# A change to a kernel

A Trainium2 kernel in raw Bass. Each change is traced through the code before it is run; then its result is given, and at the end why.

## The inputs

The reference program's inputs, by name, type and shape:

~~~text
L0_attn_x: float32 [4, 1024, 256]
L0_attn_miu_x: float32 [1, 1, 256]
L0_attn_lam: float32 [5, 1, 1, 256]
L0_attn_A: float32 [256, 160]
L0_attn_Bp: float32 [5, 32, 256]
L0_attn_td_miu: float32 [1, 1, 256]
L0_attn_tdA: float32 [256, 64]
L0_attn_tdB: float32 [64, 256]
L0_attn_u: float32 [4, 64]
L0_attn_Wk: float32 [256, 256]
L0_attn_Wv: float32 [256, 256]
L0_attn_Wr: float32 [256, 256]
L0_attn_Wo: float32 [256, 256]
L0_attn_Wg1: float32 [256, 160]
L0_attn_Wg2: float32 [160, 256]
L0_attn_gamma: float32 [256]
L0_attn_beta: float32 [256]
L0_ffn_Wr: float32 [256, 8]
L0_ffn_br: float32 [8]
L0_ffn_W1: float32 [8, 256, 512]
L0_ffn_b1: float32 [8, 512]
L0_ffn_W2: float32 [8, 512, 256]
L0_ffn_b2: float32 [8, 256]
~~~

## The kernel

This version passes the check below. Parts that the changes do not touch are left out, as marked.

~~~python
from contextlib import ExitStack
import numpy as np
import concourse.bass as bass
from concourse import mybir
F32 = mybir.dt.float32
F32R = mybir.dt.float32r
I32 = mybir.dt.int32
U32 = mybir.dt.uint32
ALU = mybir.AluOpType
ACT = mybir.ActivationFunctionType
AX = mybir.AxisListType
P = 128
# ... lines 13 to 76 left out
def program(nc, io):
    with ExitStack() as ctx:
# ... lines 79 to 96 left out
        S = sb("S", [P, 2, UB * CC, P])
# ... lines 98 to 105 left out
        expert = sb("expert", [1, FT], I32)
# ... lines 107 to 111 left out
        R, K = (RK[:, 2 * COLS * k:2 * COLS * (k + 1)].rearrange("p (u c b n) -> p u c b n", u=2, c=CC, b=UB) for k in range(2))
# ... lines 113 to 146 left out
        s = {n: ctx.enter_context(nc.semaphore("s_" + n)) for n in (
            "cv cn c1 c2 w x0 x1 x2 x3 x4 x5 x6 x7 xk ck0 ck1 ck2 z_pool omx bn ag ve rs nm xna xnd xnp tr tc sc ws lg xx hm h hi lo "
            "four hg hf hc cx ls lgc lgt bst cst wvc ew1 ew2 "
            "step exp cnt cnb bw slot att ohp inv back srow drow ex "
# ... lines 151 to 183 left out
        before = w1s[:, 1, 1, :]
# ... lines 185 to 260 left out
        def tensor_program(pe):
            def ln_transpose(j):
# ... lines 263 to 267 left out
                elif j > 1:
# ... lines 269 to 287 left out
            def first_codes():
                pe.wait_ge(s["xx"], 1)
                pe.wait_ge(s["four"], 1)
                for g in range(NS):
                    if g == 2:
                        pe.wait_ge(s["tc"], NJ - 1)
                    elif g == 4:
# ... lines 295 to 342 left out
            def table(g):
                pe.wait_ge(s["att"], 3)
                pe.wait_ge(s["h"], NCH)
                pe.wait_ge(s["ohp"], g + 1)
                for t in range(8 * g, 8 * g + 8):
                    i1 = pe.matmul(FA[:, 0:2 * FT], at_row[:, t, :], at_tile[:, t, :], start=(t == 0), stop=(t == NT - 1))
                i1.then_inc(s["inv"])
            def mixed(u, c, n):
                q = seq(u, c)
                if n == 0:
                    if u:
                        pe.wait_ge(s["cr1"], CRN * (c + 1))
                    elif c:
# ... lines 356 to 363 left out
                elif n == 1:
                    if q:
                        pe.wait_ge(s["tg"], q)
                elif n == 2:
                    pe.wait_ge(s["m"], nth(u, c, 1))
                elif n == 3:
# ... lines 370 to 530 left out
                i1.then_inc(s["sm"])
            def gate_up(u, c):
                q = seq(u, c)
                pe.wait_ge(s["tg"], q + 1)
                pe.wait_ge(s[f"gr{u}"], GRN * (c + 1))
                if not q:
                    pe.wait_ge(s["gx"], 2)
                if c < NCH - 1:
                    pe.wait_ge(s["S_new"], q + 1)
                else:
                    pe.wait_ge(s["o"], q)
                for b in range(UB):
                    pe.matmul(BB[:, b * C:(b + 1) * C], tg[:, u, b * P:(b + 1) * P], wg2[:, :], start=(b == 0), stop=False)
                for b in range(UB):
                    i1 = pe.matmul(BB[:, b * C:(b + 1) * C], tgx[:, u, b * P:(b + 1) * P], wg2x[:, :], start=False, stop=(b == UB - 1))
                i1.then_inc(s["gg"])
            def gated_back(u, c):
                pe.wait_ge(s["z"], seq(u, c) + 1)
                for b in range(UB):
                    for cc in range(CC):
                        i1 = pe.transpose(Y[:, b * C + cc * P:b * C + (cc + 1) * P], z[:, b, cc * P:(cc + 1) * P], ident)
                i1.then_inc(s["zt"])
            def output(u, c):
                pe.wait_ge(s["zc"], seq(u, c) + 1)
                for b in range(UB):
                    for cc in range(CC):
                        i1 = pe.matmul(BB[:, b * C:(b + 1) * C], zT[:, b, cc * P:(cc + 1) * P], wo[:, cc, :], start=(cc == 0), stop=(cc == 1))
                i1.then_inc(s["om"])
            number = {}
            def tokens(f):
                pe.wait_ge(s[f"xs{f % 2}"], 16 * (f // 2 + 1))
                if f == 0:
                    pe.wait_ge(s["ex"], 1)
                    pe.wait_ge(s["back"], 1)
                else:
                    pe.wait_ge(s["fh"], f)
                for cc in range(CC):
                    i1 = pe.transpose(FA[:, cc * P:(cc + 1) * P], xs[:, f % 2, cc * P:(cc + 1) * P], ident)
                i1.then_inc(s["fxt"])
                number[f] = pe.value_load(expert[0:1, f:f + 1], min_val=0, max_val=E - 1)
            def hidden(f):
                pe.wait_ge(s["fx"], f + 1)
                if f:
                    pe.wait_ge(s["fy"], f)
                pe.wait_ge(s["fw"], f + 1)
                for k in range(HC):
                    for cc in range(CC):
                        i1 = pe.matmul(FB[:, k * P:(k + 1) * P], w1s[:, cc, k, :], xsT[:, cc, :], start=(cc == 0), stop=(cc == 1))
                i1.then_inc(s["fhm"])
            def down(f):
                pe.wait_ge(s["fh"], f + 1)
                if f == 0:
                    pe.wait_ge(s["ew2"], 128)
                for k in range(HC):
                    i1 = pe.matmul(FB[:, 0:C], hsT[:, k, :], w2[:, bass.ds(number[f] * (HC * C) + k * C, C)], start=(k == 0), stop=(k == HC - 1))
                i1.then_inc(s["fym"])
            def half(h):
                u, c = h % 2, h // 2
                fa, fb, fc = tiles_of(h)
                v = other(u, c)
                mixed(u, c + 1, 0)
# ... lines 592 to 597 stand in the diff
                    tokens(fa)
                    mixed(u, c + 1, 1)
                    key_back(u, c)
                    hidden(fa)
                    decay_down(u, c + 1)
                    state(u, c)
                mixed(u, c + 1, 2)
                read_out(u, c, 0)
                read_out(u, c, 1)
                decay_up(u, c + 1)
                if short(h):
                    state(u, c)
                first_levels(*v)
                if fa is not None:
                    down(fa)
                key(u, c + 1)
                if fb is not None:
                    tokens(fb)
                mixed(u, c + 1, 3)
                gate_up(u, c)
                value(u, c + 1)
                if fb is not None:
                    hidden(fb)
                middle_levels(*v)
                mixed(u, c + 1, 4)
                if fb is not None:
                    down(fb)
                if fc is not None:
                    tokens(fc)
                receptance(u, c + 1)
                if fc is not None:
                    hidden(fc)
                last_levels(*v)
                gated_back(u, c)
                gate_down(u, c + 1)
                if not short(h + 1):
                    output(u, c)
                if fc is not None:
                    down(fc)
            for j in range(NJ):
                ln_transpose(j)
                if j:
                    ln_logits(j - 1)
            first_codes()
            ln_logits(NJ - 1)
            codes(0)
            mixed(0, 0, 0)
            mixed(0, 0, 1)
            logits_back()
            pe.wait_ge(s["w"], 208)
            decay_down(0, 0)
            mixed(0, 0, 2)
            codes_of_tokens(0)
            decay_up(0, 0)
            codes_of_tokens(1)
            key(0, 0)
            mixed(0, 0, 3)
            codes_of_tokens(2, 3, 4)
            pe.wait_ge(s["wvc"], 1)
            value(0, 0)
            totals_back()
            mixed(0, 0, 4)
            receptance(0, 0)
            counts()
            mixed(1, 0, 0)
            codes(2)
            gate_down(0, 0)
            pe.wait_ge(s["ls"], 1)
            pe.wait_ge(s["step"], 6)
            first_levels(0, 0)
            mixed(1, 0, 1)
            codes(3)
            decay_down(1, 0)
            mixed(1, 0, 2)
            decay_up(1, 0)
            middle_levels(0, 0)
            key(1, 0)
            codes(4)
            mixed(1, 0, 3)
            value(1, 0)
            last_levels(0, 0)
            mixed(1, 0, 4)
            receptance(1, 0)
            codes(5)
            gate_down(1, 0)
            mixed(0, 1, 0)
            first_levels(1, 0)
            mixed(0, 1, 1)
            key_back(0, 0)
            codes(6)
            decay_down(0, 1)
            state(0, 0)
            mixed(0, 1, 2)
            read_out(0, 0, 0)
            read_out(0, 0, 1)
            codes(7)
            decay_up(0, 1)
            table(0)
            key(0, 1)
            mixed(0, 1, 3)
            table(1)
            middle_levels(1, 0)
            gate_up(0, 0)
            value(0, 1)
# ... lines 702 to 708 stand in the diff
            for h in range(1, NU - 2):
                half(h)
            c = NCH - 1
            first_levels(1, c)
            tokens(LAST[0])
            read_out(0, c, 0)
            read_out(0, c, 1)
            hidden(LAST[0])
            gate_up(0, c)
            middle_levels(1, c)
            down(LAST[0])
            tokens(LAST[1])
            hidden(LAST[1])
            last_levels(1, c)
            gated_back(0, c)
            down(LAST[1])
            tokens(LAST[2])
            read_out(1, c, 0)
            read_out(1, c, 1)
            output(0, c)
            hidden(LAST[2])
            gate_up(1, c)
            down(LAST[2])
            gated_back(1, c)
            output(1, c)
        def vector_program(dve):
            def moments(j):
                st, mv, rs, nm = moments_of(j)
                dve.wait_ge(s[f"x{j}"], 16)
                for t in range(4):
                    i1 = dve.bn_stats(st[:, t, :], xall[:, 4 * j + t, :])
                i1.then_inc(s["bn"])
                dve.wait_ge(s["bn"], j + 1)
                if j > 1:
                    dve.wait_ge(s["xna"], j - 1)
                    dve.wait_ge(s["xnp"], j - 1)
                for t in range(4):
                    i1 = dve.bn_aggr(mv[:, t, :], st[:, t, :])
                i1.then_inc(s["ag"])
                dve.wait_ge(s["ag"], j + 1)
                dve.tensor_scalar(rs, mv[:, :, 1], EPS_LN, None, ALU.add).then_inc(s["ve"])
            def normalise(j):
                st, mv, rs, nm = moments_of(j)
                dve.wait_ge(s["rs"], j + 1)
                dve.scalar_tensor_tensor(nm, mv[:, :, 0], -1.0, rs, ALU.mult, ALU.mult).then_inc(s["nm"])
                dve.tensor_scalar(xtok[:, 4 * j + 2, :], xall[:, 4 * j + 2, :], mv[:, 2, 0:1], rs[:, 2:3], ALU.subtract, ALU.mult).then_inc(s["xnd"])
            def shifted(c):
                for cc in range(CC):
                    dve.wait_ge(s["sc"], CC * (2 + STRIPS.index(c)) + cc + 1)
                    i1 = dve.scalar_tensor_tensor(codes_in(c, cc), tokens_of(c, cc, 0), cvec(MX, cc), codes_in(c, cc), ALU.mult, ALU.add)
                i1.then_inc(s["xx"])
            def shifted_half(u):
                for cc in range(CC):
                    dve.wait_ge(s["sc"], CC * u + cc + 1)
                    for b in range(UB):
                        own = half_of(codes_in(0, cc), u)[:, :, b, :]
                        i1 = dve.scalar_tensor_tensor(own, half_of(tokens_of(0, cc, 0), u)[:, :, b, :], cvec(MX, cc), own, ALU.mult, ALU.add)
                i1.then_inc(s["xx"])
            def first_low():
                for k, (b, at, step, s0, n) in enumerate(first_strips()):
                    dve.wait_ge(s["hc"], k + 1)
# ... lines 770 to 803 left out
            ex, oh, pre = (area(n) for n in range(3))
# ... lines 805 to 811 left out
            def less_maximum():
                dve.wait_ge(s["ls"], 1)
                step(1, dve.tensor_reduce(m1, Lg, AX.X, ALU.max))
                dve.tensor_tensor(ex, Lg, bcast(m1, E), ALU.subtract).then_inc(s["step"])
            def probabilities():
                dve.wait_ge(s["exp"], 1)
                step(3, dve.tensor_reduce(m1, ex, AX.X, ALU.add))
                dve.reciprocal(m1, m1).then_inc(s["step"])
            def largest():
                dve.wait_ge(s["step"], 4)
                dve.tensor_tensor(ex, ex, bcast(m1, E), ALU.mult).then_inc(s["ve"])
                dve.wait_ge(s["ve"], NJ + 1)
                dve.tensor_reduce(prob[:, :], ex, AX.X, ALU.max).then_inc(s["ve"])
                dve.wait_ge(s["ve"], NJ + 2)
                dve.tensor_tensor(oh, ex, bcast(prob[:, :], E), ALU.is_equal).then_inc(s["ve"])
# ... lines 827 to 864 left out
            def at_rows(g):
                iota = rout[:, IOTA:IOTA + P].rearrange("p (o n) -> p o n", o=1).broadcast_to([P, 8, P])
                dve.tensor_tensor(at_row[:, 8 * g:8 * g + 8, :], iota, bcast(placef[:, 1, 8 * g:8 * g + 8], P), ALU.is_equal).then_inc(s["ohp"])
            def table():
                dve.wait_ge(s["inv"], 4)
                dve.tensor_copy(of_row[:, :, :], FA[:, 0:2 * FT].rearrange("p (x f) -> p f x", x=2)).then_inc(s["back"])
            def rows_of_tiles():
                dve.wait_ge(s["back"], 1)
                dve.tensor_copy(src_row[:, :], of_row[:, :, 0]).then_inc(s["srow"])
                dve.scalar_tensor_tensor(spare[:, :], of_row[:, :, 0], 0.0, con[:, SPARE:SPARE + 1].broadcast_to([P, FT]), ALU.is_equal, ALU.mult).then_inc(s["drow"])
                dve.wait_ge(s["drow"], 1)
                dve.scalar_tensor_tensor(dst_row[:, :], of_row[:, :, 0], -1.0, spare[:, :], ALU.add, ALU.add).then_inc(s["drow"])
            def experts_of_tiles():
                tno = rout[0:1, TILE_NO:TILE_NO + FT * (E - 1)].rearrange("p (j e) -> p j e", e=E - 1)
                w2c = flat(res[0:1, 1, :, :])[:, 0:FT * (E - 1)].rearrange("p (j e) -> p j e", e=E - 1)
                ef = small[0:1, 0:FT]
                dve.wait_ge(s["slot"], 1)
                step(15, dve.tensor_tensor(w2c, tno, en[0:1, 0:E - 1].rearrange("p (o e) -> p o e", o=1).broadcast_to([1, FT, E - 1]), ALU.is_ge))
                step(16, dve.tensor_reduce(ef, w2c, AX.X, ALU.add))
                dve.tensor_copy(expert[:, :], ef).then_inc(s["ex"])
            def mixed(u, c, n):
# ... lines 886 to 891 left out
                elif n == 1:
                    if q:
                        dve.wait_ge(s["gm"], q)
                elif n == 2:
                    if q:
                        dve.wait_ge(s["vm"], q)
                elif n == 3:
# ... lines 899 to 918 left out
            def level(u, c, li):
# ... lines 920 to 925 left out
                elif q:
# ... lines 927 to 960 left out
                dve.tensor_tensor(k2, k2, bcast(tt[:, :, 1], B), ALU.mult)
                dve.tensor_tensor(totals(u, 2 * B), tt[:, :, 0], tt[:, :, 1], ALU.mult).then_inc(s["gr"])
            def levels(u, c, *of):
                for li in of:
                    level(u, c, li)
            def decay_state(u, c):
                q = seq(u, c)
                dve.wait_ge(s["y"], q + 1)
                dve.wait_ge(s["gr"], NGROW * (q + 1))
                tot_ = D[:, u, CHUNK_TOT:CHUNK_TOT + CC * UB]
                for h in range(H2):
                    rows = slice(HEAD * h, HEAD * (h + 1))
                    Sh = S[rows, u, :, HEAD * h:HEAD * (h + 1)].rearrange("p (b c) i -> p c b i", b=UB)
                    for cc in range(CC):
                        i1 = dve.tensor_tensor(Sh[:, cc], Sh[:, cc], bcast(tot_[rows, cc * UB:(cc + 1) * UB], HEAD), ALU.mult)
                i1.then_inc(s["S_dec"])
            def add_state(u, c):
                q = seq(u, c)
                dve.wait_ge(s["sm"], q + 1)
                dve.wait_ge(s["S_dec"], q + 1)
                for h in range(H2):
                    rows = slice(HEAD * h, HEAD * (h + 1))
                    Sh = S[rows, u, :, HEAD * h:HEAD * (h + 1)]
                    i1 = dve.tensor_tensor(Sh, Sh, heads(BB[rows, 0:UB * CC * HEAD]), ALU.add)
                i1.then_inc(s["S_new"])
            def variance(u, c):
                q = seq(u, c)
                dve.wait_ge(s["sq"], q + 1)
                dve.tensor_reduce(gv, heads(squared(u, c)), AX.X, ALU.add).then_inc(s["va"])
                dve.wait_ge(s["va"], q + 1)
                dve.tensor_scalar(gv, gv, 1.0 / HEAD, EPS_GN, ALU.mult, ALU.add).then_inc(s["gv"])
            def normed(u, c):
                q = seq(u, c)
                dve.wait_ge(s["gy"], q + 1)
                if c < NCH - 1:
                    dve.wait_ge(s["sm"], q + 1)
                dve.tensor_tensor(heads(flat(yn)), heads(Y[:, :]), bcast(gy, HEAD), ALU.mult).then_inc(s["yg"])
            def affine(u, c):
                q = seq(u, c)
                dve.wait_ge(s["yg"], q + 1)
                dve.tensor_tensor(yn[:, :, :], yn[:, :, :], gab[:, 0:1, :].broadcast_to([P, UB, C]), ALU.mult).then_inc(s["ym"])
                dve.wait_ge(s["ym"], q + 1)
                dve.tensor_tensor(yn[:, :, :], yn[:, :, :], gab[:, 1:2, :].broadcast_to([P, UB, C]), ALU.add).then_inc(s["yb"])
            def gated(u, c):
                q = seq(u, c)
                dve.wait_ge(s["gg"], q + 1)
                dve.wait_ge(s["yb"], q + 1)
                dve.tensor_tensor(flat(z), flat(yn), BB[:, :], ALU.mult).then_inc(s["z"])
            def gate_terms(u, c):
                dve.wait_ge(s["th"], seq(u, c) + 1)
                dve.tensor_tensor(ghl[:, u, 1, :].bitcast(F32R), tg[:, u, UN:UN + QT], ghl[:, u, 0, :], ALU.subtract).then_inc(s["tx"])
            def expert_out(f):
                dve.wait_ge(s["fym"], f + 1)
                dve.wait_ge(s["bp"], f + 1)
                if f > 1:
                    dve.wait_ge(s[f"ys{f % 2}"], 16 * (f // 2))
                dve.scalar_tensor_tensor(ys[:, f % 2, :], FB[:, 0:C], of_row[:, f, 1:2], b2t[:, f % 2, :], ALU.mult, ALU.add).then_inc(s["fy"])
            def half(h):
                u, c = h % 2, h // 2
                fa, fb, fc = tiles_of(h)
                v = other(u, c)
# ... lines 1022 to 1029 stand in the diff
                add_state(u, c)
                grow(*v, 1)
                levels(*v, 0)
                if fa is not None:
                    expert_out(fa)
                grow(*v, 2)
                key(u, c + 1)
                levels(*v, 1)
                variance(u, c)
                mixed(u, c + 1, 3)
                grow(*v, 4)
                added(u, c + 1, 3)
                normed(u, c)
                affine(u, c)
                grow(*v, 8)
                mixed(u, c + 1, 4)
                grow(*v, 16)
                if fb is not None:
                    expert_out(fb)
                levels(*v, 2, 3, 4)
                grow(*v, 32)
                added(u, c + 1, 4)
                gated(u, c)
                grow(*v, 64)
                levels(*v, 5, 6)
                if fc is not None:
                    expert_out(fc)
            dve.wait_ge(s["z_pool"], 1)
            dve.wait_ge(s["cv"], 16)
            dve.tensor_scalar(omx, vec[:, MX:MX + CC], -1.0, 1.0, ALU.mult, ALU.add).then_inc(s["omx"])
            moments(0)
            moments(1)
            for j in range(NJ):
                normalise(j)
                if j + 2 < NJ:
                    moments(j + 2)
            weights()
            shifted_half(0)
            centred()
            shifted_half(1)
            first_low()
            mixed(0, 0, 0)
            added(0, 0, 0)
            mixed(0, 0, 1)
            added(0, 0, 1)
            mixed(0, 0, 2)
            low_codes(0)
            added(0, 0, 2)
            logits()
            less_maximum()
            key(0, 0)
            probabilities()
            mixed(0, 0, 3)
            largest()
            added(0, 0, 3)
            low_codes(1)
            shifted(2)
            mixed(0, 0, 4)
            added(0, 0, 4)
            mixed(1, 0, 0)
            added(1, 0, 0)
            tiles_of_experts()
            low_codes(2)
            shifted(3)
            grow(0, 0, 1)
            dve.wait_ge(s["z_pool"], 3)
            levels(0, 0, 0)
            levels(0, 0, 1)
            grow(0, 0, 2)
            mixed(1, 0, 1)
            added(1, 0, 1)
            mixed(1, 0, 2)
            grow(0, 0, 4)
            low_codes(3)
            shifted(4)
            grow(0, 0, 8)
            added(1, 0, 2)
            levels(0, 0, 2, 3)
            grow(0, 0, 16)
            key(1, 0)
            levels(0, 0, 4)
            grow(0, 0, 32)
            mixed(1, 0, 3)
            added(1, 0, 3)
            low_codes(4)
            shifted(5)
            mixed(1, 0, 4)
            added(1, 0, 4)
            places()
            gate_terms(0, 0)
            grow(0, 0, 64)
            levels(0, 0, 5, 6)
            slots()
            low_codes(5)
            mixed(0, 1, 0)
            shifted(6)
            added(0, 1, 0)
            gate_terms(1, 0)
            mixed(0, 1, 1)
            shifted(7)
            added(0, 1, 1)
            mixed(0, 1, 2)
            places_of_tiles()
            low_codes(6)
            at_rows(0)
            at_rows(1)
            grow(1, 0, 1)
            low_codes(7)
            levels(1, 0, 0)
            levels(1, 0, 1)
            grow(1, 0, 2)
            added(0, 1, 2)
            decay_state(0, 0)
            grow(1, 0, 4)
# ... lines 1144 to 1153 stand in the diff
            affine(0, 0)
            added(0, 1, 4)
            gated(0, 0)
            levels(1, 0, 2, 3)
# ... lines 1158 to 1166 stand in the diff
                half(h)
            c = NCH - 1
            gate_terms(1, c)
            grow(1, c, 1)
            levels(1, c, 0, 1)
            grow(1, c, 2)
            grow(1, c, 4)
            variance(0, c)
            grow(1, c, 8)
            normed(0, c)
            levels(1, c, 2, 3)
            expert_out(LAST[0])
            grow(1, c, 16)
            levels(1, c, 4)
            grow(1, c, 32)
            affine(0, c)
            gated(0, c)
            grow(1, c, 64)
            levels(1, c, 5, 6)
            expert_out(LAST[1])
            variance(1, c)
            normed(1, c)
            affine(1, c)
            gated(1, c)
            expert_out(LAST[2])
        def scalar_program(act):
            def normalise(j):
                st, mv, rs, nm = moments_of(j)
                act.wait_ge(s["nm"], j + 1)
                for t in range(2):
                    i1 = act.activation(xtok[:, 4 * j + t, :], xall[:, 4 * j + t, :], ACT.Identity, bias=nm[:, t:t + 1], scale=rs[:, t:t + 1])
                i1.then_inc(s["xna"])
            def columns(j):
                act.wait_ge(s["tr"], j + 1)
                for cc in range(CC):
                    i1 = act.activation(xrow(j, 1)[:, cc, :], pair_of(j)[cc][:, :], ACT.Copy)
                i1.then_inc(s["tc"])
            def scaled(c):
                if c > 1:
                    act.wait_ge(s["hm"], c - 1)
                else:
                    act.wait_ge(s["xnd"], NJ)
                    act.wait_ge(s["xnp"], NJ)
                for cc in range(CC):
                    act.activation(codes_in(c, cc), tokens_of(c, cc, 1), ACT.Copy, scale=omx[:, cc:cc + 1]).then_inc(s["sc"])
            def scaled_half(u):
                act.wait_ge(s["tc"], NJ - 1 + u)
                act.wait_ge(s["xna"], NJ - 1)
                act.wait_ge(s["xnd"], NJ - 1)
                act.wait_ge(s["xnp"], NJ - 1)
                for cc in range(CC):
                    act.activation(half_of(codes_in(0, cc), u), half_of(tokens_of(0, cc, 1), u), ACT.Copy, scale=omx[:, cc:cc + 1]).then_inc(s["sc"])
            def weights_of_tokens(n):
                k, cc = n % 2, n // 2
                act.wait_ge(s["xna"], 2)
                act.wait_ge(s["xnd"], 2)
                act.wait_ge(s["xnp"], 2)
                act.activation(wAs[:, k, cc, :], wA[:, cc, :], ACT.Copy, scale=omx[:, cc:cc + 1] if k else cvec(MX, cc)).then_inc(s["ws"])
            def four_copies():
                act.wait_ge(s["c1"], 48)
                act.activation(wA4.rearrange("p a (o n) -> p a o n", n=LORA),
                               wA.rearrange("p c (g o n) -> p (c g) o n", g=NS, o=1).broadcast_to([P, CC * NS, 4, LORA]), ACT.Copy).then_inc(s["four"])
# ... lines 1229 to 1256 left out
            def exponentials():
                ex = flat(res[:, 0, :, :])[:, 0:256]
                act.wait_ge(s["step"], 2)
                act.activation(ex, ex, ACT.Exp).then_inc(s["exp"])
# ... lines 1261 to 1342 left out
                act.activation(squared(u, c), Y[:, :], ACT.Square).then_inc(s["sq"])
            def gated_back(u, c):
                act.wait_ge(s["zt"], seq(u, c) + 1)
                act.activation(flat(zT), Y[:, :], ACT.Copy).then_inc(s["zc"])
            def out(u, c):
                q = seq(u, c)
                act.wait_ge(s["om"], q + 1)
                if c:
                    act.wait_ge(s[f"st{u}"], 16 * c)
                act.activation(flat(res[:, u, :, :]), BB[:, :], ACT.Copy).then_inc(s["o"])
            def last_bias(f):
                act.wait_ge(s[f"b2{f % 2}"], 16 * (f // 2 + 1))
                if f == 0:
                    act.wait_ge(s["back"], 1)
                act.activation(b2t[:, f % 2, :], b2t[:, f % 2, :], ACT.Copy, scale=of_row[:, f, 1:2]).then_inc(s["bp"])
            def first_bias():
                act.wait_ge(s["ex"], 1)
                e = act.value_load(expert[0:1, 0:1], min_val=0, max_val=E - 1)
                act.dma_start(b2t[:, 0, :], io["b2"][bass.ds(e * C, C)].partition_broadcast(P)).then_inc(s["b20"], 16)
            number = {}
            def tokens(f):
                act.wait_ge(s["fxt"], f + 1)
                if f:
                    act.wait_ge(s["fhm"], f)
                act.activation(xsT[:, :, :].rearrange("p c n -> p (c n)"), FA[:, 0:C], ACT.Copy).then_inc(s["fx"])
                number[f] = act.value_load(expert[0:1, f:f + 1], min_val=0, max_val=E - 1)
            def weights(f):
                if f:
                    act.wait_ge(s["fhm"], f)
                else:
                    act.wait_ge(s["ew1"], 144)
                    act.wait_ge(s["ex"], 1)
                n = act.value_load(expert[0:1, f:f + 1], min_val=0, max_val=E - 1)
                act.activation(w1s[:, :, :, :].rearrange("p c k n -> p (c k n)"), w1[:, bass.ds(n * (CC * HID), CC * HID)], ACT.Copy).then_inc(s["fw"])
            def rectified(f):
                act.wait_ge(s["fhm"], f + 1)
                if f:
                    act.wait_ge(s["fym"], f)
                for k in range(HC):
                    i1 = act.activation(hsT[:, k, :], FB[:, k * P:(k + 1) * P], ACT.Relu, bias=b1c[:, bass.ds(number[f] * HC + k, 1)])
                i1.then_inc(s["fh"])
            def half(h):
                u, c = h % 2, h // 2
                fa, fb, fc = tiles_of(h)
                v = other(u, c)
                if short(h):
                    spread(u, c)
                    out((h - 1) % 2, (h - 1) // 2)
                    decay_down(u, c + 1)
                    key_back(u, c)
                else:
                    tokens(fa)
                    spread(u, c)
                    last_bias(fa)
                    key_back(u, c)
                    rectified(fa)
                    decay_down(u, c + 1)
                bonus(*v)
                if fa is not None:
                    weights(fa + 1)
                squares(u, c)
# ... lines 1404 to 1409 stand in the diff
                    last_bias(fb)
                saved(*v, 4)
                value(u, c + 1)
                if fb is not None:
                    rectified(fb)
                    weights(fb + 1)
                saved(*v, 16)
                if fc is not None:
                    tokens(fc)
                saved(*v, 32)
                if fc is not None:
                    last_bias(fc)
                receptance(u, c + 1)
                if fc is not None:
                    rectified(fc)
                gated_back(u, c)
                block(*v)
                if h == NU - 3:
                    bonus(u, c + 1)
                gate_down(u, c + 1)
                if h == NU - 3:
                    spread(*v)
                if fc is not None:
                    weights(fc + 1)
                if not short(h + 1):
                    out(u, c)
            act.dma_start(vec[:, :], io["vec"]).then_inc(s["cv"], 16)
            act.dma_start(con[:, :], io["con"]).then_inc(s["cn"], 16)
            for dst, src in ((wrt, io["Wr"].rearrange("(c p) n -> p c n", p=P)),
                             (wA, io["A"].rearrange("(c p) n -> p c n", p=P)), (brr[:, :], io["br"].partition_broadcast(P))):
                act.dma_start(dst, src).then_inc(s["c1"], 16)
            act.wait_ge(s["z_pool"], 1)
            act.activation(small[:, 60:61], mhalf, ACT.Identity)
            act.wait_ge(s["omx"], 1)
            for j in range(NJ):
                normalise(j)
                if j:
                    columns(j - 1)
                else:
                    four_copies()
                if 3 <= j < 3 + 2 * CC:
                    weights_of_tokens(j - 3)
            scaled_half(0)
            columns(NJ - 1)
            scaled_half(1)
            first_codes()
            logits_kept()
            codes(0)
            act.wait_ge(s["w"], 208)
            decay_down(0, 0)
            decay(0, 0)
            exponentials()
            codes(1)
            scaled(2)
            value(0, 0)
            totals_kept()
            receptance(0, 0)
            counted()
            bonus(0, 0)
            codes(2)
            scaled(3)
            gate_down(0, 0)
            saved(0, 0, 2)
            saved(0, 0, 4)
            codes(3)
            decay_down(1, 0)
            scaled(4)
            decay(1, 0)
            saved(0, 0, 16)
            saved(0, 0, 32)
            codes(4)
            scaled(5)
            value(1, 0)
            act.wait_ge(s["z_pool"], 4)
            block(0, 0)
            receptance(1, 0)
            bonus(1, 0)
            codes(5)
            scaled(6)
            gate_down(1, 0)
            spread(0, 0)
            key_back(0, 0)
            scaled(7)
            codes(6)
            decay_down(0, 1)
            squares(0, 0)
            codes(7)
            decay(0, 1)
            saved(1, 0, 2)
            saved(1, 0, 4)
            saved(1, 0, 16)
            value(0, 1)
            receptance(0, 1)
            gated_back(0, 0)
            saved(1, 0, 32)
# ... lines 1505 to 1511 stand in the diff
            tokens(LAST[0])
            last_bias(LAST[0])
            saved(1, c, 2)
            saved(1, c, 4)
            squares(0, c)
            rectified(LAST[0])
            weights(LAST[1])
            saved(1, c, 16)
            tokens(LAST[1])
            last_bias(LAST[1])
            saved(1, c, 32)
            rectified(LAST[1])
            block(1, c)
            gated_back(0, c)
            spread(1, c)
            weights(LAST[2])
            tokens(LAST[2])
            last_bias(LAST[2])
            squares(1, c)
            out(0, c)
            rectified(LAST[2])
            gated_back(1, c)
            out(1, c)
        def gpsimd_program(pool):
            def inverse_deviation(j):
                rs = moments_of(j)[2]
                pool.wait_ge(s["ve"], j + 1)
                pool.tensor_tensor(rs, rs, mhalf[:, 0:1].broadcast_to([P, 4]), ALU.pow).then_inc(s["rs"])
            def normalise(j):
                st, mv, rs, nm = moments_of(j)
                pool.wait_ge(s["rs"], j + 1)
                pool.tensor_scalar(xtok[:, 4 * j + 3, :], xall[:, 4 * j + 3, :], mv[:, 3, 0:1], rs[:, 3:4], ALU.subtract, ALU.mult).then_inc(s["xnp"])
            def difference(u, c):
                q = seq(u, c)
                if q:
                    pool.wait_ge(s["m"], 5 * q)
                else:
                    pool.wait_ge(s["tc"], 3)
                if q == 1:
                    pool.wait_ge(s["tc"], NJ - 1)
                elif c == NCH // 2:
                    pool.wait_ge(s["tc"], NJ)
                pool.tensor_tensor(ba[:, :, :, :], xunit(u, c, 0), xunit(u, c, 1), ALU.subtract).then_inc(s["ba"])
            def deviation(u, c):
                pool.wait_ge(s["gv"], seq(u, c) + 1)
                pool.tensor_tensor(gy, gv, mhalf[:, 0:1].broadcast_to([P, UB * GROUPS]), ALU.pow).then_inc(s["gy"])
            def tokens(f):
                if f == 0:
                    pool.wait_ge(s["srow"], 1)
                    pool.wait_ge(s["xk"], 16 * (NJ + 1))
                if f > 1:
                    pool.wait_ge(s["fxt"], f - 1)
                pool.indirect_dma_start(xs[:, f % 2, :], None, xn_d, bass.IndirectOffsetOnAxis(src_row[:, f:f + 1], 0)).then_inc(s[f"xs{f % 2}"], 16)
            landed = [("out", 16 * (NCH + 1))]
            def after_last_sum(name, count):
                pool.wait_ge(s[landed[-1][0]], landed[-1][1])
                landed.append((name, count))
            def expert_rows(f):
                if f == 0:
                    pool.wait_ge(s["drow"], 2)
                pool.wait_ge(s["fy"], f + 1)
# ... lines 1573 to 1606 left out
            pool.memset(AP_[:, :, :, :, :], 0.0).then_inc(s["z_pool"])
            pool.memset(aT, 0.0).then_inc(s["z_pool"])
            for j in range(NJ):
                inverse_deviation(j)
                normalise(j)
            pool.memset(aT1, 0.0).then_inc(s["z_pool"])
            difference(0, 0)
            difference(1, 0)
            difference(0, 1)
            deviation(0, 0)
            difference(1, 1)
            tokens(0)
            tokens(1)
            for h in range(1, NU - 2):
                half(h)
            c = NCH - 1
            attention_rows(1, c - 1)
            deviation(0, c)
            tokens(LAST[2])
            expert_rows(LAST[0])
            expert_rows(LAST[1])
            deviation(1, c)
            attention_rows(0, c)
            expert_rows(LAST[2])
            attention_rows(1, c)
        def sync_program(sp):
            def load(j):
                sp.dma_start(xall[:, 4 * j:4 * j + 4, :], xdr[j, :, :, :]).then_inc(s[f"x{j}"], 16)
            def keep_codes(c):
                sp.wait_ge(s["hi"], c + 1)
                sp.wait_ge(s["lo"], c + 1)
                for t in range(NB):
                    sp.dma_start(kept(c, t), codes_hl[c % 3][LORA * t:LORA * (t + 1), :, :, :].rearrange("p x i n -> p x (i n)")).then_inc(s[f"ck{c % 3}"], 16)
            def codes(u, c):
                q = seq(u, c)
                if c:
                    sp.wait_ge(s["mm"], nth(u, c - 1, 4))
                src = cd_d[2 * LORA * c:2 * LORA * (c + 1), :].rearrange("r (s b n) -> r s b n", s=NS, b=NB)
                for k in range(2):
                    sp.dma_start(cd[2 * LORA * k:2 * LORA * (k + 1), u, :, :].rearrange("r s (b n) -> r s b n", b=UB),
                                 src[:, :, UB * u:UB * (u + 1), :]).then_inc(s[f"cr{u}"], 16)
            def keep_gate(u, c):
                sp.wait_ge(s["th"], seq(u, c) + 1)
                sp.wait_ge(s["tx"], seq(u, c) + 1)
                if c:
                    sp.wait_ge(s[f"gr{u}"], GRN * c)
                own = gd_d[2 * LORA * u:2 * LORA * (u + 1), :]
                for t in range(4):
                    sp.dma_start(own[:, QT * t:QT * (t + 1)].rearrange("(x r) n -> r x n", x=2), ghl[LORA * t:LORA * (t + 1), u, :, :]).then_inc(s[f"gd{u}"], 16)
            def gate(u, c):
                sp.wait_ge(s[f"gd{u}"], GDN * (c + 1))
                if c:
                    sp.wait_ge(s["gg"], seq(u, c) - 1)
                for k in range(2):
                    sp.dma_start(tgx[2 * LORA * k:2 * LORA * (k + 1), u, :].bitcast(F32), gd_d[2 * LORA * u:2 * LORA * (u + 1), :]).then_inc(s[f"gr{u}"], 16)
            def out_is_x(k):
                if k < NCH:
                    at = slice(NB * P * k, NB * P * (k + 1))
                    sp.dma_start(io["out"][at, :], io["x"][at, :]).then_inc(s["out"], 16)
                else:
                    sp.dma_start(io["out"][TOK:TOK + P, :], io["x"][0:P, :]).then_inc(s["out"], 16)
# ... lines 1668 to 1673 stand in the diff
                u, c = h % 2, h // 2
                if c + 1 + u < NCH:
                    codes(1 - u, c + 1 + u)
                keep_gate(*other(u, c))
                for f in tiles_of(h):
                    if f is not None:
                        bias(f + 1)
                gate(*other(u, c))
            for j in range(NJ):
                load(j)
            sp.dma_start(w1s[:, 1, 1:3, :], io["before"].rearrange("p (k n) -> p k n", k=2)).then_inc(s["bw"], 16)
            for q in range(4):
                sp.dma_start(braw[LORA * q:LORA * (q + 1), :, :], io["Bp"].rearrange("s r c -> r s c")).then_inc(s["c2"], 16)
            sp.dma_start(rout, io["rout"]).then_inc(s["c2"], 16)
            for dst, src in (
                    (tdA[:, :, :], io["tdA"].rearrange("(c p) n -> p c n", p=P)), *((tdB[TDR * b:TDR * (b + 1), :], io["tdB"]) for b in range(UB)),
                    (wk[:, :, :], io["WkT"].rearrange("(c p) n -> p c n", p=P)),
                    (wv[:, :, :], io["WvT"].rearrange("(c p) n -> p c n", p=P)),
                    (wr[:, :, :], io["WrT"].rearrange("(c p) n -> p c n", p=P)),
                    (wg1[:, :, :], io["Wg1"].rearrange("(c p) n -> p c n", p=P)),
                    (wo[:, :, :], io["WoT"].rearrange("(c p) n -> p c n", p=P)),
                    (wg2[:, :], io["Wg2"][0:P, :]), (sq[:, 0, :], io["Wg2"][P:2 * P, :]),
                    (gab[:, 0, :], io["gamma"].partition_broadcast(P)), (gab[:, 1, :], io["beta"].partition_broadcast(P)),
                    (msk[:, :, :], io["msk"])):
                sp.dma_start(dst, src).then_inc(s["w"], 16)
            sp.wait_ge(s["z_pool"], 2)
            sp.dma_start(xn_d[0:1, :], hsT[0:1, 0:CC, :]).then_inc(s["xk"], 16)
            for j in range(NJ):
                sp.wait_ge(s["xna"], j + 1)
                sp.wait_ge(s["xnd"], j + 1)
                sp.wait_ge(s["xnp"], j + 1)
                sp.dma_start(xkr[j, :, :, :], xtok[:, 4 * j:4 * j + 4, :]).then_inc(s["xk"], 16)
            keep_codes(0)
            for k in range(2):
                out_is_x(k)
            sp.wait_ge(s["ck0"], CSN)
            codes(1, 0)
            for k in range(2, 4):
                out_is_x(k)
            keep_codes(1)
            out_is_x(4)
            sp.wait_ge(s["ck1"], CSN)
            codes(0, 1)
            for c in range(2, NCH - 1):
                keep_codes(c)
                if c + 3 <= NCH:
                    out_is_x(c + 3)
                if c == 5:
                    keep_gate(0, 0)
                elif c == 6:
                    gate(0, 0)
                    keep_gate(1, 0)
            keep_codes(NCH - 1)
            gate(1, 0)
            codes(1, 1)
            for k in range(3):
                sp.wait_ge(s[f"ck{k}"], CSN * ((NCH + 2 - k) // 3))
            sp.dma_start(b1c[:, :], io["b1c"]).then_inc(s["ew1"], 16)
            for e in range(E):
                sp.dma_start(w1[:, e * CC * HID:(e + 1) * CC * HID].rearrange("p (c n) -> p c n", c=CC),
                             io["W1"][e].rearrange("(c p) n -> p c n", p=P)).then_inc(s["ew1"], 16)
            for e in (7, 0, 1, 2, 3, 4, 5, 6):
                if e < 4:
                    sp.wait_ge(s["inv"], e + 1)
                sp.dma_start(w2[:, e * HC * C:(e + 1) * HC * C].rearrange("p (c n) -> p c n", c=HC),
# ... lines 1739 to 1745 left out
            sp.wait_ge(s["out"], 16 * (NCH + 1))
            sp.wait_ge(s["st0"], 16 * NCH)
            sp.wait_ge(s["st1"], 16 * NCH)
            for u in range(2):
                sp.wait_ge(s[f"ys{u}"], 16 * ((FT + 1 - u) // 2))
# ... lines 1751 to 1774 left out
    before = np.zeros((P, 2 * P), np.float32)
# ... lines 1776 to 1782 left out
    con, rout, msk, before = constants()
# ... lines 1784 to 1802 left out
~~~

## The check

Each version is built for the chip and then run in the instruction-level simulator with its race detector on. The run must end, and the outputs must be finite and agree with the reference within bounds. A version can fail by a data race, a semaphore race, a deadlock, NaN or inf, wrong values, a read of memory that it has not written, or a refusal by the build. The simulator fills memory that was never written with NaN and refuses most reads of bytes that still belong to an earlier tile. The race detector takes semaphore waits and drains, with what follows from them, as order. Queue order serves between TensorE's matmuls and transposes, except in the row-tile case below; on another engine it does not order a compute instruction's write after an earlier compute instruction's read, whatever the distance. It also counts as data races, when nothing orders them, two engines on one PSUM bank and 32-partition quadrant, reads included; two matmuls from different row tiles of one tiling mode into one bank and quadrant; and two Pool instructions in which different Q7 cores both read or both write the same 16 partitions, the cores being counted from each operand's start partition. A wait on an engine's compute instruction covers its earlier compute instructions. Most reads of SBUF or PSUM bytes last written under another tensor's name are refused, padding included.

## Change 1, to the kernel above

~~~diff
--- before.py
+++ after.py
@@ -592,6 +592,8 @@
                 if short(h):
                     output((h - 1) % 2, (h - 1) // 2)
                     mixed(u, c + 1, 1)
+                    if h == 1:
+                        table(3)
                     decay_down(u, c + 1)
                     key_back(u, c)
                 else:
@@ -702,7 +704,6 @@
             mixed(0, 1, 4)
             table(2)
             receptance(0, 1)
-            table(3)
             gated_back(0, 0)
             gate_down(0, 1)
             last_levels(1, 0)
@@ -1022,8 +1023,14 @@
                 mixed(u, c + 1, 0)
                 added(u, c + 1, 0)
                 gate_terms(*v)
+                if h == 1:
+                    at_rows(3)
                 mixed(u, c + 1, 1)
                 added(u, c + 1, 1)
+                if h == 1:
+                    experts_of_tiles()
+                    table()
+                    rows_of_tiles()
                 mixed(u, c + 1, 2)
                 added(u, c + 1, 2)
                 decay_state(u, c)
@@ -1144,10 +1151,9 @@
             add_state(0, 0)
             key(0, 1)
             variance(0, 0)
+            at_rows(2)
             grow(1, 0, 8)
             mixed(0, 1, 3)
-            at_rows(2)
-            at_rows(3)
             added(0, 1, 3)
             normed(0, 0)
             mixed(0, 1, 4)
@@ -1158,9 +1164,6 @@
             grow(1, 0, 16)
             levels(1, 0, 4)
             grow(1, 0, 32)
-            experts_of_tiles()
-            table()
-            rows_of_tiles()
             grow(1, 0, 64)
             levels(1, 0, 5, 6)
             for h in range(1, NU - 2):
@@ -1404,6 +1407,7 @@
                 decay(u, c + 1)
                 saved(*v, 2)
                 if h == 1:
+                    first_bias()
                     weights(0)
                 if fb is not None:
                     tokens(fb)
@@ -1505,7 +1509,6 @@
             gate_down(0, 1)
             act.wait_ge(s["z_pool"], 5)
             block(1, 0)
-            first_bias()
             for h in range(1, NU - 2):
                 half(h)
             c = NCH - 1
@@ -1668,6 +1671,8 @@
             def bias(f):
                 if f > 1:
                     sp.wait_ge(s["fy"], f - 1)
+                elif f == 1:
+                    sp.wait_ge(s["ex"], 1)
                 e = sp.value_load(expert[0:1, f:f + 1], min_val=0, max_val=E - 1)
                 sp.dma_start(b2t[:, f % 2, :], io["b2"][bass.ds(e * C, C)].partition_broadcast(P)).then_inc(s[f"b2{f % 2}"], 16)
             def half(h):
~~~

### Trace

1. The diff by hunk.
 - PE `half`: at `h == 1`, in the `short` branch, adds `table(3)` (FA, semaphores `ohp`, `inv`).
 - PE prologue: drops `table(3)` after `receptance(0, 1)`.
 - DVE `half(1)`: adds `at_rows(3)` after `gate_terms(*v)`, then `experts_of_tiles()`, `table()`, `rows_of_tiles()` after `added(u, c + 1, 1)`.
 - DVE prologue: `at_rows(2)` goes ahead of `grow(1, 0, 8)`, `at_rows(3)` goes.
 - DVE prologue: the three routing calls go.
 - ACT `half(1)`: `first_bias()` before `weights(0)`.
 - ACT prologue: `first_bias()` goes.
 - SP `bias`: `f == 1` waits `ex` 1.

2. Does `half(1)` enter the `short` branch, or is `table(3)` lost? The PE prologue has `gated_back(0, 0)` but no printed `output(0, 0)`. The branch calls `output((h - 1) % 2, (h - 1) // 2)`, which is `output(0, 0)` at h = 1. ACT likewise calls `out(0, 0)` only there. ACT's `weights(0)` at `h == 1` comes after the branch, so `fa` cannot be tile 0 either. The branch is taken, and `inv` reaches 4 as before.

3. Does `table(3)` deadlock with DVE? PE order in half(1): `mixed(1,1,0)`, `output(0,0)`, `mixed(1,1,1)`, `table(3)`, which waits `ohp` 4. DVE order: `mixed(1,1,0)`, `added(1,1,0)`, `gate_terms(0,1)`, `at_rows(3)`, `mixed(1,1,1)`, `added(1,1,1)`, then `table()` waiting `inv` 4. `gate_terms(0,1)` waits `th` at `seq(0,1)+1`; PE and ACT both run `gate_down(0, 1)` in their prologues. So `at_rows(3)` needs only PE work ahead of `table(3)`. PE's `output(0,0)` waits `zc` 1, from ACT's prologue `gated_back(0, 0)`. No cycle there.

4. Pool: `tokens(0)` stands in its prologue and waits `srow` 1, now raised inside half(1). Does DVE need later Pool work first? The difference feeding unit (1,1) is `difference(1, 1)`, issued before `tokens(0)`; `deviation(0, 0)` precedes it too. `deviation(1, 0)` is wanted only by `normed(1,0)`, after `rows_of_tiles()` in DVE order. Pool resumes in time.

5. SP: the w2 loop waits `inv` up to 4 before e = 3, so SP now stops until half(1). What must it give before `table(3)`? `codes(1, 1)`, `gate(1, 0)` and all `ew1` loads (16 + 8·16 = 144) come before the w2 loop. `codes(0, 2)`, `keep_gate(0, 1)` and the biases come after, and feed later work. Lines 1739 to 1745 are left out. `gate_up(0, 0)` waits `gx` 2 in the PE prologue, and its producer is not printed; it preceded `table(3)` already, but so close that a producer behind the w2 waits would newly matter. In the earlier version `gate_up(0,0)` also stood before `table(3)` on PE, so such a producer would have hung then as well. Closed.

6. FA holds one open accumulation: `start=(t == 0)`, `stop=(t == NT - 1)`. Between `table(2)` and `table(3)` now stand `receptance(0,1)`, `gated_back(0,0)` (Y), `gate_down(0,1)`, `last_levels(1,0)`, `mixed(1,1,0)`, `output(0,0)` (BB) and `mixed(1,1,1)`. The Trainium skill's PSUM page says a `first_mm` clears the bits of the whole bank in its quadrants, so any of them in FA's bank would spoil the partial sum that `table(3)` adds to. Their outputs are mostly in left-out lines. The loop gives evidence: `tokens(f)` writes FA after waiting only for `xs` and `fh`. `tokens(fa)` directly follows `mixed(u, c+1, 0)`, whose result DVE reads in `mixed`/`added`; sharing FA would be an unguarded bank conflict. `mixed(…,1)` runs between `tokens(fa)` and `hidden(fa)`, while ACT reads FA. `gate_down` and `last_levels` feed ACT `gate_down` and `block`, which come after `rectified(fc)`, so `fh` would not cover those reads before the next `tokens`. From `table(0)` on, FA looks exclusive to the tables and experts. The next FA write, `tokens(0)`, waits `back`.

7. at_row bytes. `at_rows(3)` writes `at_row[:, 24:32, :]`, 8·128 = 1024 columns, and SP loads w2 slot e < 4 only after `inv` e + 1; that fits at_row strips sharing w2 slots of HC·C columns. Slot 3 waits `inv` 4, and slots 4 to 6 are issued after that same wait. If `rout` shared w2, the old order would already have raced, since `inv` never waited for `experts_of_tiles`. `at_rows(2)` still precedes PE's need, and moving it ahead of `grow(1,0,8)` adds no wait.

8. Scratch: `w2c` is in `res[0:1, 1, ...]`, FT·7 elements. ACT `out(0, 0)` in half(1) writes `res[:, 0]`, the other half. `out(1, 0)` writes `res[:, 1]` after `om`, after PE `output(1,0)`, after `z` of `gated(1,0)`; that DVE instruction follows `experts_of_tiles`, and a wait on an engine's compute instruction covers its earlier compute instructions. Closed for these two writers. `squared(u, c)` is defined in a left-out line, and `squares(1,0)` comes after `read_out(1,0)`; whether it touches `res[:, 1]` cannot be read.

9. Are `en` and `placef` overwritten by the earlier ACT `out(0,0)`? Their definitions are left out. `ex` is known to be `flat(res[:, 0, :, :])[:, 0:256]`, so views of `res` exist; an `en` or `placef` in `res[:, 0]` would be hit, because `output(0,0)` on PE does not wait for `at_rows(3)`. Nothing printed puts them there; they are read under names of their own.

10. Who could read `expert` early? PE `tokens(0)` waits `ex` and `back`; ACT `first_bias` and `weights(0)` wait `ex`. SP `bias(1)` lost its implied order, since `keep_gate(0,1)` waits `tx` of `gate_terms(0,1)`, which now precedes `experts_of_tiles`; the new `sp.wait_ge(s["ex"], 1)` restores it. `bias(2)` waits `fy` 1, which follows `ex` on DVE.

11. `b20`: `first_bias` takes it to 16. `bias(2)` adds the next 16 only after `fy` 1, which needs `bp` 1, which waited `b20` 16. One DMA in flight at a time. ACT reaches `first_bias` after `saved(0,1,2)`; `ex` rests on nothing later on ACT. The `weights(0)` write of w1s comes after `squares(1,0)`, whose PE `read_out` follows `table(3)`, so no table operand is hit.

12. `step` 15 and 16 keep their order on DVE after `slot`, and `rows_of_tiles` still follows `back`. Nothing new is oddly placed for its engine: SP value loads and DMA, DVE reading one PSUM operand.

13. No printed line gives a fault. The riskiest new access is SP's read of `expert` for `bias(1)`, closed by `sp.wait_ge(s["ex"], 1)`; the residual risk is an unseen alias of `en`, `placef` or `squared` in `res`. The forecast is a pass.

Verdict before the run: it passes the check (chance of passing: 75 in 100).

### Result

The version passed the check. It also gave the right result on a Trainium2 chip.

## Why change 1 passed

A near version failed with a data race:

~~~text
RaceCondition: Single-core race (core 0)
READ(expert) without proper synchronization with prior op WRITE(expert) which is DVE instruction #286, but this READ is only synchronized with DVE instructions through #280.
Prior Instruction I-7037 : DVE TensorCopy wait:S[s_step]>=16 out=[dt.int32@expert_set:[[39, 1], [1, 39]]] in=[dt.float32@small_set:[[96, 1], [1, 39]]]  update:S[s_ex]++1
Current Instruction I-12982 :  SP TensorLoad out=[R[SP_tmp_load_expert_12981]] in=[dt.int32@expert_set+1:[[39, 1], [1, 1]]] 
~~~

From that version to this one:

~~~diff
--- before.py
+++ after.py
@@ -1672,4 +1672,6 @@
                 if f > 1:
                     sp.wait_ge(s["fy"], f - 1)
+                elif f == 1:
+                    sp.wait_ge(s["ex"], 1)
                 e = sp.value_load(expert[0:1, f:f + 1], min_val=0, max_val=E - 1)
                 sp.dma_start(b2t[:, f % 2, :], io["b2"][bass.ds(e * C, C)].partition_broadcast(P)).then_inc(s[f"b2{f % 2}"], 16)
~~~

The weak point is the `expert` table that SP reads in `bias(1)`. Before the change, DVE ran `experts_of_tiles()` in its prologue, ahead of `gate_terms(*v)` in `half(1)`. SP's `keep_gate(*other(u, c))` waits `s["tx"]`, which those gate terms raise. A wait on an engine's compute instruction covers its earlier compute instructions (a rule of the check), so that wait also covered `expert`.

The change puts `experts_of_tiles()` after `gate_terms(*v)`, so `tx` no longer covers the write. In `bias(f)` the only earlier wait was for `f > 1`, on `fy`; `f == 1` had none. The new `sp.wait_ge(s["ex"], 1)` meets exactly the increment on `dve.tensor_copy(expert[:, :], ef).then_inc(s["ex"])`.

The near version lacks only that branch. Its message names the pair: I-7037, the DVE copy that updates `s_ex`, is DVE #286, while SP's load I-12982 of `expert_set+1`, index 1, is ordered only through #280. Counted back from the copy, #280 is the `at_rows(3)` instruction, right after `gate_terms`.

The added wait makes no cycle: `ex` rests on `slot`, not on SP work after `bias(1)`. `table(3)` needs `at_rows(3)`, whose predecessors in DVE's `half(1)` use PE work issued before `table(3)`.

The trace in hindsight. Step 10 decided it: it saw that `tx` of `gate_terms(0,1)` now precedes the `expert` write and that the `ex` wait restores the order. The near run confirms this.

Step 6 is false where it says `tokens(f)` writes FA "after waiting only for `xs` and `fh`": for f = 0 it waits `xs`, `ex` and `back`, and no `fh`. The step's own end names `back`, so its conclusion stands.

Step 5's "would newly matter" is wrong: `gate_up(0, 0)` precedes `table(3)` on PE in both versions, as its next sentences grant.

Steps 2, 5, 6, 7, 8 and 9 leaned on left-out lines or inference. The pass settles, for the simulated run, that FA's accumulation survived and that no alias of `en`, `placef` or `squared` did harm.

To carry over. When a producer moves later on its engine, find each reader on another queue that was ordered only through a neighbouring instruction's semaphore, and check that a wait on the producer's own, or on that of a later compute instruction of its engine, now orders it, the first loop index included.
